# A change to a kernel

A Trainium2 kernel in raw Bass. Each change is traced through the code before it is run; then its result is given, and at the end why.

## The inputs

From the reference program:

~~~python
kernel_name = 'mk_gnn_resnorm_d4_gnn_r8_b7a13d'
~~~

The reference program's inputs, by name, type and shape:

~~~text
x: float32 [6250, 256]
src: int32 [100000]
dst: int32 [100000]
L0_gnn_W1: float32 [256, 128]
L0_gnn_b1: float32 [128]
L0_gnn_W2: float32 [128, 64]
L0_gnn_b2: float32 [64]
L0_gnn_W3: float32 [64, 32]
L0_gnn_b3: float32 [32]
L0_gnn_W4: float32 [32, 64]
L0_gnn_b4: float32 [64]
L0_gnn_W5: float32 [64, 128]
L0_gnn_b5: float32 [128]
L0_gnn_W6: float32 [128, 256]
L0_gnn_b6: float32 [256]
L1_gnn_W: float32 [256, 256]
L1_gnn_b: float32 [256]
L2_gnn_Wq: float32 [256, 256]
L2_gnn_Wk: float32 [256, 256]
L2_gnn_Wv: float32 [256, 256]
L2_gnn_Wo_w: float32 [256, 256]
L2_gnn_Wo_b: float32 [256]
L2_gnn_ln1_g: float32 [256]
L2_gnn_ln1_b: float32 [256]
L2_gnn_ln2_g: float32 [256]
L2_gnn_ln2_b: float32 [256]
L2_gnn_ffn_w1: float32 [256, 512]
L2_gnn_ffn_b1: float32 [512]
L2_gnn_ffn_w2: float32 [512, 256]
L2_gnn_ffn_b2: float32 [256]
L3_gnn_W: float32 [256, 256]
L3_gnn_att_src: float32 [256]
L3_gnn_att_dst: float32 [256]
L3_gnn_bias: float32 [256]
L3_gnn_W_ih: float32 [1024, 256]
L3_gnn_W_hh: float32 [1024, 256]
~~~

## The kernel

This version passes the check below. Parts that the changes do not touch are left out, as marked.

~~~python
from contextlib import ExitStack
import concourse.bass as bass
from concourse import mybir
F32 = mybir.dt.float32
I32 = mybir.dt.int32
BF16 = mybir.dt.bfloat16
ALU = mybir.AluOpType
ACT = mybir.ActivationFunctionType
AX = mybir.AxisListType
DVE = mybir.EngineType.DVE
PE = mybir.EngineType.PE
ds = bass.ds
P = 128
N = 6250
E = 100000
D = 256
TILES = -(-N // P)
TP = TILES + TILES % 2
NP = TP * P
CHUNKS = -(-E // P)
U = 16
HALF = U // 2
TURNS = -(-(CHUNKS + TILES - 1) // U)
VISITS = TURNS * U
VT = -(-(VISITS + U) // P) * P
VB = VT // P
CROWS = CHUNKS + 2
NO_NODE = 1 << 20
HEADS = 8
HD = D // HEADS
EC, EP = 800, 125
SUM_BANKS = 4
SBANK = 4
BIAS_W = {"L0_gnn_b1": 128, "L0_gnn_b2": 64, "L0_gnn_b3": 32, "L0_gnn_b4": 64, "L0_gnn_b5": 128,
          "L0_gnn_b6": 256, "L1_gnn_b": 256, "L2_gnn_Wo_b": 256, "L2_gnn_ln1_g": 256, "L2_gnn_ln1_b": 256,
          "L2_gnn_ln2_g": 256, "L2_gnn_ln2_b": 256, "L2_gnn_ffn_b2": 256, "L3_gnn_bias": 256}
EPS = 1e-5
class Steps:
    def __init__(self, eng, sem):
        self.eng, self.sem, self.base, self.n, self.i, self.per = eng, sem, 0, 0, None, 0
    def link(self, ins):
        ins.then_inc(self.sem, 1)
        self.n += 1
        self.eng.wait_ge(self.sem, self.base + self.n if self.i is None else self.i * self.per + (self.base + self.n))
    def enter(self, i, per):
        self.base += self.n
        self.i, self.per, self.n = i, per, 0
    def leave(self, turns):
        assert self.n == self.per, (self.n, self.per)
        self.base += self.per * turns
        self.n, self.i = 0, None
def build_program(nc, a, out, last_stage=99):
    ctx = ExitStack()
    with ctx:
        def sb(name, shape, dt=F32):
            return ctx.enter_context(nc.sbuf_tensor(name, shape, dt))
        def sem(name):
            return ctx.enter_context(nc.semaphore(name))
        X = sb("X", [P, TP * D])
        ACC = sb("ACC", [P, TP * (D + HEADS)])
        S = sb("S", [P, (VISITS + HALF) * HEADS])
        ring = sb("ring", [P, U, D])
        idx_tab = sb("idx_tab", [P, VT], I32)
        idx_now = sb("idx_now", [P, U], I32)
        dloc = sb("dloc", [P, VT])
        dlast = sb("dlast", [P, VT])
        tile_of = sb("tile_of", [1, VT], I32)
        dis = sb("dis", [P, TP])
        onehot = sb("onehot", [P, U, P])
        iota = sb("iota", [P, P])
        ident = sb("ident", [P, P + 1])
        ones = sb("ones", [P, P])
        onehotT = sb("onehotT", [P, 2, HALF, P])
        message = sb("message", [P, 4, D])
        early = message[:, :, :].rearrange("p u d -> p (u d)")
        W1 = early[:, 0:256].rearrange("p (k n) -> p k n", k=2)
        W6 = early[:, 256:512]
        early_bias = {"L0_gnn_b1": early[:, 512:640], "L0_gnn_b5": early[:, 640:768], "L0_gnn_b6": early[:, 768:1024]}
        bias = {n: early_bias[n] if n in early_bias else sb("bc_" + n, [P, w]) for n, w in BIAS_W.items()}
        Wqkv = S[:, 1100:1100 + 6 * D].rearrange("p (w k n) -> p w k n", w=3, k=2)
        weight = sb("weight", [P, 2, HALF * HEADS])
        minus = sb("minus", [P, 2, HALF * HEADS])
        node_max = sb("node_max", [P, TP * HEADS])
        node_src = sb("node_src", [P, TP])
        node_e = sb("node_e", [P, TP, 2])
        src_now = sb("src_now", [P, U])
        small = sb("small", [P, 64])
        moments = sb("moments", [P, TP, 6])
        mean = sb("mean", [P, TP])
        rstd = sb("rstd", [P, TP])
        tmp2 = sb("tmp2", [P, TP])
        shift = sb("shift", [P, TP])
        root = sb("root", [P, TP])
# ... lines 94 to 102 left out
        def accv(lo, n, dt=F32, p=P):
            v = ACC[0:p, lo:lo + n]
            return v if dt == F32 else v.bitcast(dt)
# ... lines 106 to 145 left out
        bank = [ctx.enter_context(nc.psum_tensor(f"bank{i}", [P, 512], F32)) for i in range(8)]
        edges_d = nc.dram_tensor("edges_d", (CROWS, 2 * P), I32).ap()
        widths = [128, 64, 32, 32, 64, 128, 256]
        tables = [nc.dram_tensor(f"table{p}", (NP, w), F32).ap() for p, w in enumerate(widths)]
        k_table = nc.dram_tensor("k_table", (NP, D), F32).ap()
        v_table = nc.dram_tensor("v_table", (NP, D), F32).ap()
        xp_table = nc.dram_tensor("xp_table", (NP, D), F32).ap()
        src_table = nc.dram_tensor("src_table", (NP, 1), F32).ap()
        AW = D + HEADS
        GW = D + 1
        accoff = [0, 0, 0, 0, 1600, 4800, 0]
        def acc_tile(p, t):
            return ACC[:, ds(t * widths[p] + accoff[p], widths[p])]
# ... lines 159 to 179 left out
        sums_ready = sem("sums_ready")
        sums_added = sem("sums_added")
        rows_used = sem("rows_used")
# ... lines 183 to 187 left out
        kv_out = sem("kv_out")
# ... lines 189 to 203 left out
        weights_minus = sem("weights_minus")
        weights_ready = sem("weights_ready")
        acc_zero = sem("acc_zero")
        parts_set = sem("parts_set")
        parts_joined = sem("parts_joined")
# ... lines 209 to 227 left out
        d_pre = sem("d_pre")
# ... lines 229 to 236 left out
        def setup_sync(sp):
# ... lines 238 to 249 left out
            for k, name in enumerate(("L3_gnn_att_src", "L3_gnn_att_dst")):
                sp.dma_start(att[:, 2 * k:2 * k + 2], a[name].rearrange("(o p) -> p o", p=P),
                             allow_slow_non_contiguous=True).then_inc(natural_in, 16)
            full_t = N // P
            sp.dma_start(X[:, 0:full_t * D].rearrange("p (t d) -> p t d", d=D),
# ... lines 255 to 260 left out
            for dst, src in loads:
                sp.dma_start(dst, src, allow_slow_non_contiguous=True).then_inc(weights_in, 16)
            for name, w in BIAS_W.items():
                sp.dma_start(bias[name][:, :], a[name].rearrange("(o d) -> o d", o=1).to_broadcast([P, w])
# ... lines 265 to 271 left out
        def setup_pool(pool):
# ... lines 273 to 278 left out
            pool.memset(ident[:, :], 0.0).then_inc(consts_set, 1)
            pool.memset(ones[:, :], 1.0).then_inc(consts_set, 1)
            pool.memset(zero_b, 0.0).then_inc(consts_set, 1)
            pool.wait_ge(consts_set, 6)
# ... lines 283 to 296 left out
        def setup_tensor(pe):
# ... lines 298 to 322 left out
            pe.matmul(bank[3][0:TILES, 0:P], zero_b[:, 0:TILES], zero_b, start=False, stop=True,
                      skip_group_check=True).then_inc(setup_pe, 1)
            pe.wait_ge(setup_dve, 2)
            pe.transpose(bank[4][:, 0:TILES], hist, ident[0:TILES, 0:TILES]).then_inc(setup_pe, 1)
            pe.matmul(bank[5][0:TILES - 1, 0:1], tri[0:TILES, 0:TILES - 1], small[0:TILES, 20:21], start=True,
                      stop=True).then_inc(setup_pe, 1)
            pe.wait_ge(setup_dve, 4)
            for k in range(VB):
# ... lines 331 to 350 left out
        def setup_scalar(act):
            act.sem_inc(d_evac, 2)
            act.sem_inc(ot_copied, 2)
            act.sem_inc(src_copied, 2)
            for n, (dst, _) in enumerate(nat_blocks):
                act.wait_ge(weight_turned, n + 1)
                act.copy(dst, bank[n % 2][:, 0:P]).then_inc(weight_copied, 1)
            act.wait_ge(weight_turned, len(nat_blocks) + 1)
            act.copy(L3T[:, :, D:D + 2], bank[2][:, 0:4].rearrange("p (b k) -> p b k", b=2)).then_inc(weight_copied, 1)
        roots = [0, 0]
        def inverse_root(v, st, x, tmp, n):
            y = tmp2[:, 0:n]
            v.sem_inc(root_asked, 1)
            roots[0] += 1
            v.wait_ge(root_taken, roots[0])
            st.link(v.reciprocal(tmp, tmp))
            st.link(v.tensor_tensor(y, tmp, tmp, ALU.mult))
            st.link(v.tensor_tensor(y, y, x, ALU.mult))
            st.link(v.tensor_scalar(y, y, -0.5, 1.5, ALU.mult, ALU.add))
            st.link(v.tensor_tensor(x, y, tmp, ALU.mult))
        def take_root(act, x, tmp):
            roots[1] += 1
            act.wait_ge(root_asked, roots[1])
            act.activation(tmp, x, ACT.Sqrt).then_inc(root_taken, 1)
        def setup_vector(v, st):
# ... lines 376 to 445 left out
            st.link(v.tensor_scalar(dlast[:, :], dlast[:, :], -1.0, None, ALU.add))
        def gather_rows(pool, g, table, w, used, base, stored, stored_sem=table_out):
            with pool.Fori(0, TURNS) as i:
                for h in range(2):
                    pool.wait_ge(used, i * U + (base + h * HALF + HALF))
                    pool.tensor_copy(idx_now[:, h * HALF:(h + 1) * HALF],
                                     idx_tab[:, ds(i * U + h * HALF, HALF)]).then_inc(idx_copied, 1)
                    pool.wait_ge(idx_copied, i * 2 + (g * 2 * TURNS + h + 1))
                    pool.wait_ge(stored_sem, stored)
                    pool.sem_inc(gathers_asked, 1)
                    for j in range(h * HALF, (h + 1) * HALF):
                        nc.gpsimd.indirect_dma_start(ring[:, j, 0:w], None, table,
                                                     bass.IndirectOffsetOnAxis(idx_now[:, j:j + 1], 0)
                                                     ).then_inc(rows_in[j], 16)
        def load_tiles(eng, regs, i, lo, n):
            eng.load(regs[0:n], tile_of[0:1, ds(i * U + lo, n)])
            return [eng.snap(r, min_val=0, max_val=TILES - 1) for r in regs[0:n]]
        def sum_tensor(pe, p, g, m, oh_base):
            w = widths[p]
            with pe.Fori(0, TURNS) as i:
                for j in range(U):
                    pe.wait_ge(rows_in[j], i * 16 + 16 * (g * TURNS + 1))
                    pe.wait_ge(onehot_ready, i * U + (oh_base + j + 1))
                    pe.wait_ge(sums_added, i * U + (m * VISITS + j + 1))
                    pe.matmul(bank[SBANK + j % SUM_BANKS][:, 0:w], onehot[:, j, :], ring[:, j, 0:w], start=True,
                              stop=True).then_inc(sums_ready, 1)
        def build_onehot(v, i, j, ahead, table=None):
            v.tensor_scalar(onehot[:, (j + ahead) % U, :], iota[:, :], (dloc if table is None else table)[:, ds(i * U + j + ahead, 1)],
                            None, ALU.is_equal).then_inc(onehot_ready, 1)
        def sum_vector(v, p, m, regs):
            w = widths[p]
            for j in range(HALF):
                build_onehot(v, 0, j, 0)
            with v.Fori(0, TURNS) as i:
                tile = load_tiles(v, regs, i, 0, U)
                for j in range(U):
                    build_onehot(v, i, j, HALF)
                    v.wait_ge(sums_ready, i * U + (U + m * VISITS + j + 1))
                    v.wait_ge(sums_added, i * U + (SUM_BANKS + m * VISITS + j))
                    acc = acc_tile(p, tile[j])
                    v.tensor_tensor(acc, acc, bank[SBANK + j % SUM_BANKS][:, 0:w], ALU.add).then_inc(sums_added, 1)
        def dense_tensor(pe, q, w_in, weights, w_out):
            kb = -(-w_in // P)
# ... lines 489 to 506 left out
        def bring(eng, q, src, w, given=None, base=0):
            with eng.Fori(0, TP // 2) as i:
                for u in range(2):
                    eng.wait_ge(d_turned, i * 2 + (q * TP + 2))
                    if given is not None:
                        eng.wait_ge(given, i * 2 + (base + u + 1))
                    eng.tensor_copy(pre[:, u, 0:w], src(i * 2 + u)).then_inc(d_pre, 1)
        def dense_scalar(act, q, w_in, func):
            kb = -(-w_in // P)
            kw = min(w_in, P)
            with act.Fori(0, TP // 2) as i:
                for u in range(2):
                    act.wait_ge(d_turned, i * 2 + (q * TP + u + 3))
                    act.wait_ge(d_product, i * 2 + (q * TP + 2))
                    act.activation(turned[0:kw, u, 0:kb, :], bank[u][0:kw, 0:kb * P].rearrange("p (k n) -> p k n", k=kb),
                                   func).then_inc(d_evac, 1)
        def table_sync(sp, done, base, table, w, off, sem_out):
            with sp.Fori(0, TP // 2) as i:
                sp.wait_ge(done, i * 2 + (base + 2))
                sp.dma_start(table[ds(i * 2 * P, 2 * P), :].rearrange("(t p) d -> p t d", p=P),
                             ACC[:, ds(i * 2 * w + off, 2 * w)].rearrange("p (t d) -> p t d", t=2)).then_inc(sem_out, 16)
        def acc_of(p):
            return lambda t: acc_tile(p, t)
        def x_of(t):
            return X[:, ds(t * D, D)]
        def col(tab, t, w=1):
            return tab[:, ds(t * w, w)]
# ... lines 534 to 546 left out
        def after(v, st, q, per, post, pre_=None):
            with v.Fori(0, TP // 2) as i:
                st.enter(i, per)
                if pre_ is not None:
                    for u in range(2):
                        pre_(i * 2 + u, u)
                for u in range(2):
                    v.wait_ge(d_product, i * 2 + (q * TP + u + 3))
                    post(i * 2 + u, u)
                st.leave(TP // 2)
        def scaled_layer_in(v, p, bname):
            w = widths[p]
            def f(t, u):
                v.scalar_tensor_tensor(out=pre[:, u, 0:w], in0=acc_tile(p, t), scalar=col(dis, t), in1=bias[bname][:, :],
                                       op0=ALU.mult, op1=ALU.add).then_inc(d_pre, 1)
            return f
        def product_scaled(v, p):
            def f(t, u):
                v.tensor_scalar(acc_tile(p, t), bank[2 + u][:, 0:widths[p]], col(dis, t), None, ALU.mult).then_inc(d_post, 1)
            return f
        def product_biased(v, st, p, bname):
            w = widths[p]
            def f(t, u):
                st.link(v.scalar_tensor_tensor(out=mid[:, u, 0:w], in0=bank[2 + u][:, 0:w], scalar=col(dis, t),
                                               in1=bias[bname][:, :], op0=ALU.mult, op1=ALU.add))
                v.tensor_scalar(acc_tile(p, t), mid[:, u, 0:w], 0.0, col(dis, t), ALU.max, ALU.mult).then_inc(d_post, 1)
            return f
        def residual_in(v, st, bname, relu):
            def f(t, u):
                st.link(v.scalar_tensor_tensor(out=mid[:, u, :], in0=bank[2 + u][:, 0:D], scalar=col(dis, t),
                                               in1=bias[bname][:, :], op0=ALU.mult, op1=ALU.add))
                if relu:
                    st.link(v.tensor_scalar(mid[:, u, :], mid[:, u, :], 0.0, None, ALU.max))
                st.link(v.tensor_tensor(x_of(t), mid[:, u, :], x_of(t), ALU.add))
                v.bn_stats(col(moments[:, :, :].rearrange("p t s -> p (t s)"), t, 6), x_of(t)).then_inc(d_post, 1)
            return f
        def norm_x(v, st, q):
            v.wait_ge(d_post, q * TP + 2)
            norm_factors(v, st)
            with v.Fori(0, TP // 2) as i:
                for u in range(2):
                    t = i * 2 + u
                    v.tensor_scalar(x_of(t), x_of(t), col(rstd, t), col(shift, t), ALU.mult, ALU.add).then_inc(x_ready, 1)
        def scale_rows(act, p, sem_done):
            with act.Fori(0, TP // 2) as i:
                for u in range(2):
                    t = i * 2 + u
                    act.wait_ge(x_ready, t + 1)
                    act.activation(acc_tile(p, t), x_of(t), ACT.Copy, scale=col(dis, t)).then_inc(sem_done, 1)
        def twice_scaled(v, st, p, bname, sem_done):
            w = widths[p]
            with v.Fori(0, TP // 2) as i:
                st.enter(i, 2)
                for u in range(2):
                    t = i * 2 + u
                    st.link(v.scalar_tensor_tensor(out=mid[:, u, 0:w], in0=acc_tile(p, t), scalar=col(dis, t),
                                                   in1=bias[bname][:, :], op0=ALU.mult, op1=ALU.add))
                    v.tensor_scalar(acc_tile(p, t), mid[:, u, 0:w], col(dis, t), None, ALU.mult).then_inc(sem_done, 1)
                st.leave(TP // 2)
        OH_SUM = VISITS + HALF
        OH_TWO = VISITS + U
        OT_PASS = 2 * (2 * TURNS + 1)
        h3_done = sem("h3_done")
        t7_done = sem("t7_done")
        def turn_onehots(pe, i, h, o, r, hh):
            for q in range(2):
                pe.wait_ge(onehot_ready, i * U + (o + h * HALF + 4 * q + 4))
                pe.wait_ge(ot_copied, i * 4 + (r * OT_PASS + 2 * h + q + 1))
                for c in range(4):
                    t = pe.transpose(bank[q][:, c * P:(c + 1) * P], onehot[:, hh * HALF + 4 * q + c, :], ident[:, 0:P])
                t.then_inc(ot_turned, 1)
        def copy_turned(act, i, h, r, m, hh):
            for q in range(2):
                act.wait_ge(ot_turned, i * 4 + (r * OT_PASS + 2 * h + q + 1))
                act.wait_ge(sums_ready, i * U + (m * VISITS + h * HALF + HALF))
                act.copy(onehotT[:, hh, 4 * q:4 * q + 4, :], bank[q][:, :].rearrange("p (c n) -> p c n", c=4)
                         ).then_inc(ot_copied, 1)
        def score_tensor(pe, o, r, m, regs):
            turn_onehots(pe, 0, 0, o, r, 0)
            with pe.Fori(0, TURNS) as i:
                for h in range(2):
                    turn_onehots(pe, i, h + 1, o, r, 1 - h)
                    tile = load_tiles(pe, regs, i, h * HALF, HALF)
                    for j in range(HALF):
                        if j % 4 == 0:
                            pe.wait_ge(ot_copied, i * 4 + (r * OT_PASS + 2 * h + j // 4 + 3))
                        pe.wait_ge(rows_used, i * U + (h * HALF + j + U - 3))
                        pe.matmul(bank[SBANK + j % SUM_BANKS][:, 0:D], onehotT[:, h, j, :],
                                  ACC[:, ds(tile[j] * D, D)], start=True, stop=True).then_inc(sums_ready, 1)
        def score_scalar(act, r, m):
            copy_turned(act, 0, 0, r, m, 0)
            with act.Fori(0, TURNS) as i:
                for h in range(2):
                    copy_turned(act, i, h + 1, r, m, 1 - h)
        def score_vector(v, g, m):
            for j in range(U):
                build_onehot(v, 0, j, 0)
            with v.Fori(0, TURNS) as i:
                for j in range(U):
                    v.wait_ge(sums_ready, i * U + (U + m * VISITS + j + 1))
                    v.wait_ge(rows_in[j], i * 16 + 16 * (g * TURNS + 1))
                    v.tensor_tensor(message[:, j % 2, :], bank[SBANK + j % SUM_BANKS][:, 0:D], ring[:, j, :],
                                    ALU.mult).then_inc(rows_used, 1)
                    build_onehot(v, i, j, U)
                    v.wait_ge(rows_used, i * U + (U + j + 1))
                    v.tensor_reduce(S[:, ds(i * (U * HEADS) + j * HEADS, HEADS)],
                                    message[:, j % 2, :].rearrange("p (h d) -> p h d", h=HEADS), AX.X,
                                    ALU.add).then_inc(scores_done, 1)
        def running_max(v, st, run_, dst_, tmp_):
            k = 1
            while k < P:
                st.link(v.tensor_tensor(tmp_[:, :, k:P], dst_[:, :, k:P], dst_[:, :, 0:P - k], ALU.is_equal))
                st.link(v.tensor_tensor(tmp_[:, :, k:P], tmp_[:, :, k:P], run_[:, :, 0:P - k], ALU.mult))
                st.link(v.tensor_tensor(run_[:, :, k:P], run_[:, :, k:P], tmp_[:, :, k:P], ALU.max))
                k *= 2
        def blocks(x):
            return x.rearrange("p (b n) -> p b n", n=P)
        GROUP = 4 * P // HEADS
        GROUPS = VISITS // GROUP
# ... lines 666 to 678 left out
        def segment_scalar(act):
            act.wait_ge(scores_done, VISITS)
            with act.Fori(0, GROUPS) as g:
                act.copy(st_s, S[:, ds(g * 512, 512)]).then_inc(hs_s, 1)
                act.wait_ge(hs_turned, g + 2)
                act.copy(run, bank[0][:, :]).then_inc(hs_run, 1)
                act.wait_ge(hs_back, g + 1)
                act.copy(ACC[:, ds(g * 512, 512)], bank[2][:, :]).then_inc(hs_out, 1)
        def segment_pool(pool):
            pool.wait_ge(scores_done, VISITS)
            with pool.Fori(0, GROUPS) as g:
                pool.wait_ge(hs_turned, g + 1)
                pool.tensor_copy(st_d.rearrange("p (v h) -> p v h", h=HEADS),
                                 dloc[:, ds(g * GROUP, GROUP)].unsqueeze(2).to_broadcast([P, GROUP, HEADS])
                                 ).then_inc(hs_d, 1)
        def segment_vector(v, st):
            with v.Fori(0, GROUPS) as g:
                st.enter(g, 22)
                v.wait_ge(hs_run, g + 1)
                st.link(v.tensor_copy(run_dst, bank[1][:, :]))
                running_max(v, st, blocks(run), blocks(run_dst), blocks(run_tmp))
                v.tensor_copy(small[:, 30:31], run[:, 0:1]).then_inc(hs_done, 1)
                st.leave(GROUPS)
        def sweep_tensor(pe, o, s, w, src):
            with pe.Fori(0, TURNS) as i:
                for h in range(2):
                    pe.wait_ge(sweep_max, i * U + (s * VISITS + h * HALF + HALF))
                    for j in range(HALF):
                        pe.wait_ge(onehot_ready, i * U + (o + h * HALF + j + 1))
                        t = pe.matmul(bank[h][:, j * w:(j + 1) * w], onehot[:, h * HALF + j, :],
                                      src[:, ds(i * (U * w) + (h * HALF + j) * w, w)], start=True, stop=True)
                    t.then_inc(sweep_ready, 1)
        def sweep_vector(v, s, w, dst, regs):
            part = [dst[:, 0:TP * w]] + [ringf[:, 2560 + k * TP * HEADS:2560 + k * TP * HEADS + TP * w] for k in range(3)]
            for k in range(1, 4):
                v.memset(part[k], 0.0).then_inc(parts_set, 1)
            v.wait_ge(parts_set, 3 * (s + 1))
            for j in range(HALF):
                build_onehot(v, 0, j, 0, dlast)
            with v.Fori(0, TURNS) as i:
                tile = load_tiles(v, regs, i, 0, U)
                for h in range(2):
                    for j in range(HALF):
                        build_onehot(v, i, h * HALF + j, HALF, dlast)
                    v.wait_ge(sweep_ready, i * 2 + (s * 2 * TURNS + h + 1))
                    for j in range(HALF):
                        v.wait_ge(sweep_max, i * U + (U + s * VISITS + h * HALF + j - 3))
                        m = part[j % 4][:, ds(tile[h * HALF + j] * w, w)]
                        v.tensor_tensor(m, m, bank[h][:, j * w:(j + 1) * w], ALU.max).then_inc(sweep_max, 1)
        def join_parts(v, st, s, w, dst):
            v.wait_ge(sweep_max, U + (s + 1) * VISITS)
            for k in range(3):
                st.link(v.tensor_tensor(dst[:, 0:TP * w], dst[:, 0:TP * w],
                                        ringf[:, 2560 + k * TP * HEADS:2560 + k * TP * HEADS + TP * w], ALU.max))
        EXPAND_AT, MINUS_AT = 2, 6
        def expand(pe, i, h, r, b, w, nodes, regs, hh):
            tile = load_tiles(pe, regs, i, h * HALF, HALF)
            pe.wait_ge(ot_copied, i * 4 + (r * OT_PASS + 2 * h + 4))
            pe.wait_ge(weights_minus, i * 2 + (b * (2 * TURNS + 1) + h + 1))
            for j in range(HALF):
                t = pe.matmul(bank[2 + hh][:, j * w:(j + 1) * w], onehotT[:, hh, j, :], nodes[:, ds(tile[j] * w, w)],
                              start=True, stop=True)
            t.then_inc(expand_ready, 1)
        def weighted_tensor(pe, o, r, b, w, nodes, regs, main):
            turn_onehots(pe, 0, 0, o, r, 0)
            expand(pe, 0, 0, r, b, w, nodes, regs, 0)
            with pe.Fori(0, TURNS) as i:
                for h in range(2):
                    turn_onehots(pe, i, h + 1, o, r, 1 - h)
                    for j in range(HALF):
                        if j == EXPAND_AT:
                            expand(pe, i, h + 1, r, b, w, nodes, regs, 1 - h)
                        main(pe, i, h, j)
        def attention_main(pe, i, h, j):
            k = h * HALF + j
            pe.wait_ge(rows_used, i * U + (U + VISITS + k + 1))
            pe.wait_ge(sums_added, i * U + (7 * VISITS + k + 1))
            s = bank[SBANK + j % SUM_BANKS]
            pe.matmul(s[:, 0:D], onehot[:, k, :], message[:, j % 4, :], start=True, stop=True)
            pe.matmul(s[:, D:AW], onehot[:, k, :], weight[:, h, j * HEADS:(j + 1) * HEADS], start=True,
                      stop=True).then_inc(sums_ready, 1)
        def gat_main(pe, i, h, j):
            k = h * HALF + j
            pe.wait_ge(rows_in[k], i * 16 + 16 * (10 * TURNS + 1))
            pe.wait_ge(scaled_ready, i * U + (k + 1))
            pe.wait_ge(sums_added, i * U + (8 * VISITS + k + 1))
            s = bank[SBANK + j % SUM_BANKS]
            scaled = message[:, j % 4, 0:P]
            pe.matmul(s[:, 0:D], scaled, ring[:, k, :], start=True, stop=True)
            pe.matmul(s[:, D:GW], scaled, ones[:, 0:1], start=True, stop=True).then_inc(sums_ready, 1)
        def weighted_scalar(act, r, m, b, n):
            def exps(i, h, hh):
                act.wait_ge(weights_minus, i * 2 + (b * (2 * TURNS + 1) + h + 3))
                act.activation(weight[:, hh, 0:n], minus[:, hh, 0:n], ACT.Exp).then_inc(weights_ready, 1)
            copy_turned(act, 0, 0, r, m, 0)
            exps(0, 0, 0)
            with act.Fori(0, TURNS) as i:
                for h in range(2):
                    copy_turned(act, i, h + 1, r, m, 1 - h)
                    exps(i, h + 1, 1 - h)
        def attention_minus(v, st, i, h, hh):
            v.wait_ge(expand_ready, i * 2 + (h + 1))
            x = minus[:, hh, :]
            st.link(v.tensor_tensor(x, S[:, ds(i * (U * HEADS) + h * HALF * HEADS, HALF * HEADS)],
                                    bank[2 + hh][:, 0:HALF * HEADS], ALU.subtract))
            v.tensor_scalar(x, x, 0.0, None, ALU.min).then_inc(weights_minus, 1)
        def gat_minus(v, st, i, h, hh):
            v.wait_ge(expand_ready, i * 2 + (2 * TURNS + 1 + h + 1))
            x = minus[:, hh, 0:HALF]
            got = bank[2 + hh][:, 0:2 * HALF].rearrange("p (v k) -> p v k", k=2)
            st.link(v.tensor_tensor(x, asrc[:, ds(i * U + h * HALF, HALF)], got[:, :, 0], ALU.add))
            st.link(v.scalar_tensor_tensor(out=x, in0=x, scalar=0.2, in1=x, op0=ALU.mult, op1=ALU.max))
            st.link(v.tensor_tensor(x, x, got[:, :, 1], ALU.subtract))
            v.tensor_scalar(x, x, 0.0, None, ALU.min).then_inc(weights_minus, 1)
        def weighted_vector(v, st, b, m, aw, minus_, steps, prepare, regs):
            for j in range(U):
                build_onehot(v, 0, j, 0)
            minus_(v, st, 0, 0, 0)
            with v.Fori(0, TURNS) as i:
                st.enter(i, 2 * steps)
                tile = load_tiles(v, regs, i, 0, U)
                def add(k):
                    v.wait_ge(sums_ready, i * U + (U + m * VISITS + k + 1))
                    v.wait_ge(sums_added, i * U + (SUM_BANKS + (7 + b) * VISITS + k))
                    acc = ACC[:, ds(tile[k] * aw, aw)]
                    v.tensor_tensor(acc, acc, bank[SBANK + k % SUM_BANKS][:, 0:aw], ALU.add).then_inc(sums_added, 1)
                    build_onehot(v, i, k, U)
                for h in range(2):
                    v.wait_ge(weights_ready, i * 2 + (b * (2 * TURNS + 1) + h + 1))
                    for j in range(HALF):
                        prepare(v, i, h, j)
                        if j >= 2:
                            add(h * HALF + j - 2)
                        if j == MINUS_AT:
                            minus_(v, st, i, h + 1, 1 - h)
                    add(h * HALF + HALF - 2)
                    add(h * HALF + HALF - 1)
                st.leave(TURNS)
        def weigh_rows(v, i, h, j):
            k = h * HALF + j
            v.wait_ge(rows_in[k], i * 16 + 16 * (8 * TURNS + 1))
            v.tensor_tensor(message[:, j % 4, :].rearrange("p (h d) -> p h d", h=HEADS),
                            ring[:, k, :].rearrange("p (h d) -> p h d", h=HEADS),
                            weight[:, h, j * HEADS:(j + 1) * HEADS].unsqueeze(2).to_broadcast([P, HEADS, HD]),
                            ALU.mult).then_inc(rows_used, 1)
        def weigh_onehot(v, i, h, j):
            k = h * HALF + j
            v.tensor_scalar(message[:, j % 4, 0:P], onehot[:, k, :], weight[:, h, j:j + 1], None, ALU.mult
                            ).then_inc(scaled_ready, 1)
        SCALE = float(HD) ** -0.5
        kv_stage = S[:, 0:1024].rearrange("p (k u d) -> p k u d", k=2, u=2)
        def qkv_vector(v, q):
            with v.Fori(0, TP // 2) as i:
                v.wait_ge(kv_out, i * 32 + 32)
                for u in range(2):
                    v.wait_ge(d_product, i * 2 + (q * TP + u + 3))
                    v.tensor_scalar(ACC[:, ds(i * (2 * D) + u * D, D)], bank[2 + u][:, 0:D], SCALE, None,
                                    ALU.mult).then_inc(kv_ready, 1)
                    v.tensor_copy(kv_stage[:, 0, u, :], bank[2 + u][:, D:2 * D]).then_inc(kv_ready, 1)
                    v.tensor_copy(kv_stage[:, 1, u, :], bank[4 + u][:, 0:D]).then_inc(d_post, 1)
        def kv_sync(sp, q):
            sp.sem_inc(kv_out, 32)
            with sp.Fori(0, TP // 2) as i:
                sp.wait_ge(d_post, i * 2 + (q * TP + 4))
                sp.wait_ge(kv_ready, i * 4 + 4)
                for k, table in enumerate((k_table, v_table)):
                    sp.dma_start(table[ds(i * 2 * P, 2 * P), :].rearrange("(t p) d -> p t d", p=P),
                                 kv_stage[:, k]).then_inc(kv_out, 16)
        def y_of(t):
            return ACC[:, ds(t * D, D)]
        moments_f = moments[:, :, :].rearrange("p t s -> p (t s)")
        def attention_out(v, st, q):
            with v.Fori(0, TP // 2) as i:
                st.enter(i, 6)
                for u in range(2):
                    t = i * 2 + u
                    rec = small[:, 32 + 8 * u:40 + 8 * u]
                    st.link(v.tensor_scalar(rec, ACC[:, ds(t * AW + D, HEADS)], 1e-8, None, ALU.add))
                    st.link(v.reciprocal(rec, rec))
                    v.tensor_tensor(pre[:, u, :].rearrange("p (h d) -> p h d", h=HEADS),
                                    ACC[:, ds(t * AW, D)].rearrange("p (h d) -> p h d", h=HEADS),
                                    rec.unsqueeze(2).to_broadcast([P, HEADS, HD]), ALU.mult).then_inc(d_pre, 1)
                for u in range(2):
                    t = i * 2 + u
                    v.wait_ge(d_product, i * 2 + (q * TP + u + 3))
                    st.link(v.tensor_tensor(mid[:, u, :], bank[2 + u][:, 0:D], bias["L2_gnn_Wo_b"][:, :], ALU.add))
                    v.tensor_tensor(y_of(t), mid[:, u, :], x_of(t), ALU.add).then_inc(y_ready, 1)
                    v.wait_ge(y_ready, t + 1)
                    v.bn_stats(col(moments_f, t, 6), y_of(t)).then_inc(d_post, 1)
                st.leave(TP // 2)
        def norm_gain(v, st, t, u, src, gain, offset):
            st.link(v.tensor_scalar(mid[:, u, :], src, col(rstd, t), col(shift, t), ALU.mult, ALU.add))
            st.link(v.tensor_tensor(mid[:, u, :], mid[:, u, :], gain, ALU.mult))
        def norm_y(v, st, q):
            v.wait_ge(d_post, q * TP + 2)
            norm_factors(v, st)
            with v.Fori(0, TP // 2) as i:
                st.enter(i, 4)
                for u in range(2):
                    t = i * 2 + u
                    norm_gain(v, st, t, u, y_of(t), bias["L2_gnn_ln1_g"][:, :], None)
                    v.tensor_tensor(y_of(t), mid[:, u, :], bias["L2_gnn_ln1_b"][:, :], ALU.add).then_inc(y_ready, 1)
                st.leave(TP // 2)
# ... lines 882 to 903 left out
        def ffn_scalar(act, q):
            with act.Fori(0, TP // 2) as i:
                for u in range(2):
                    act.wait_ge(d_turned, i * 2 + (q * TP + u + 3))
                    act.wait_ge(d_product, i * 2 + (q * TP + 2))
                    act.copy(turned[:, u], bank[u][:, 0:D].rearrange("p (k n) -> p k n", k=2)).then_inc(d_evac, 1)
                for u in range(2):
                    act.wait_ge(h_product, i * 2 + (u + 1))
                    for f in range(4):
                        t = act.activation(hidden[:, u, f, :], bank[2 + u][:, f * P:(f + 1) * P], ACT.Gelu,
                                           bias=fb1[:, f:f + 1])
                    t.then_inc(h_done, 1)
        def ffn_vector(v, st, q):
            with v.Fori(0, TP // 2) as i:
                st.enter(i, 4)
                for u in range(2):
                    t = i * 2 + u
                    v.wait_ge(d_product, i * 2 + (q * TP + u + 3))
                    st.link(v.tensor_tensor(mid[:, u, :], bank[4 + u][:, 0:D], bias["L2_gnn_ffn_b2"][:, :], ALU.add))
                    st.link(v.tensor_tensor(y_of(t), mid[:, u, :], y_of(t), ALU.add))
                    v.bn_stats(col(moments_f, t, 6), y_of(t)).then_inc(d_post, 1)
                st.leave(TP // 2)
# ... lines 926 to 937 left out
        def xp_vector(v, q):
            with v.Fori(0, TP // 2) as i:
                for u in range(2):
                    t = i * 2 + u
                    v.wait_ge(d_product, i * 2 + (q * TP + u + 3))
                    v.tensor_copy(ACC[:, ds(t * GW, D)], bank[2 + u][:, 0:D])
                    v.tensor_copy(node_src[:, ds(t, 1)], bank[2 + u][:, D:D + 1])
                    v.tensor_copy(node_e[:, :, :].rearrange("p t k -> p (t k)")[:, ds(t * 2, 1)],
                                  bank[2 + u][:, D + 1:D + 2]).then_inc(d_post, 1)
        def xp_sync(sp, q):
            with sp.Fori(0, TP // 2) as i:
                sp.wait_ge(d_post, i * 2 + (q * TP + 4))
                sp.dma_start(xp_table[ds(i * 2 * P, 2 * P), :].rearrange("(t p) d -> p t d", p=P),
                             ACC[:, ds(i * 2 * GW, 2 * GW)].rearrange("p (t d) -> p t d", t=2)[:, :, 0:D]).then_inc(xp_out, 16)
            sp.wait_ge(src_rows_ready, 1)
            sp.dma_start(src_table.rearrange("(t p) o -> t (p o)", p=P), src_rows).then_inc(src_out, 16)
        def gather_sources(pool, g):
            with pool.Fori(0, TURNS) as i:
                for h in range(2):
                    pool.wait_ge(src_copied, i * 2 + (h + 1))
                    pool.tensor_copy(idx_now[:, h * HALF:(h + 1) * HALF],
                                     idx_tab[:, ds(i * U + h * HALF, HALF)]).then_inc(idx_copied, 1)
                    pool.wait_ge(idx_copied, i * 2 + (g * 2 * TURNS + h + 1))
                    pool.wait_ge(src_out, 16)
                    pool.sem_inc(gathers_asked, 1)
                    for j in range(h * HALF, (h + 1) * HALF):
                        nc.gpsimd.indirect_dma_start(src_now[:, j:j + 1], None, src_table,
                                                     bass.IndirectOffsetOnAxis(idx_now[:, j:j + 1], 0)
                                                     ).then_inc(rows_in[j], 16)
        def copy_sources(act, g):
            with act.Fori(0, TURNS) as i:
                for h in range(2):
                    for j in range(h * HALF, (h + 1) * HALF):
                        act.wait_ge(rows_in[j], i * 16 + 16 * (g * TURNS + 1))
                    act.copy(asrc[:, ds(i * U + h * HALF, HALF)], src_now[:, h * HALF:(h + 1) * HALF]).then_inc(src_copied, 1)
        def least_tensor(pe):
            pe.wait_ge(src_up, 1)
            pe.transpose(bank[0][0:TP, 0:P], node_src[:, :], ident[:, 0:P]).then_inc(src_turned, 1)
            pe.wait_ge(least_step, 1)
            pe.transpose(bank[2][0:1, 0:P], small[:, 50:51], ident[:, 0:P]).then_inc(least_turned, 1)
            pe.wait_ge(least_step, 2)
            pe.matmul(bank[3][:, 0:1], ones[0:1, :], small[0:1, 51:52], start=True, stop=True).then_inc(least_turned, 1)
        L3_GROUPS = [(0, 4), (4, VB - 4)]
        def gat_segment_tensor(pe):
# ... lines 982 to 994 left out
        def gat_segment_scalar(act):
            for g, (b0, nb) in enumerate(L3_GROUPS):
                act.wait_ge(hs_turned, GROUPS + g + 2)
                act.copy(run[:, 0:nb * P], bank[0][:, 0:nb * P]).then_inc(hs_run, 1)
                act.wait_ge(hs_back, GROUPS + g + 1)
                act.copy(run_src[:, b0 * P:(b0 + nb) * P], bank[2][:, 0:nb * P]).then_inc(hs_out, 1)
        def gat_segment_vector(v, st):
            for g, (b0, nb) in enumerate(L3_GROUPS):
                v.wait_ge(hs_run, GROUPS + g + 1)
                st.link(v.tensor_copy(run_dst[:, 0:nb * P], bank[1][:, 0:nb * P]))
                running_max(v, st, blocks(run[:, 0:nb * P]), blocks(run_dst[:, 0:nb * P]), blocks(run_tmp[:, 0:nb * P]))
                v.tensor_copy(small[:, 30:31], run[:, 0:1]).then_inc(hs_done, 1)
        def gat_maxima_before(v, st, q):
# ... lines 1008 to 1017 left out
            st.link(v.memset(asrc[:, VISITS:VT], 0.0))
            v.wait_ge(src_copied, 2 * TURNS + 2)
            v.tensor_scalar(asrc_up, asrc, small[:, 52:53], None, ALU.subtract).then_inc(src_up, 1)
        def gat_maxima_after(v, st):
            e_max, a_dst = node_e[:, :, 1], node_e[:, :, 0]
            st.link(v.tensor_scalar(node_max[:, 0:TP], node_max[:, 0:TP], small[:, 52:53], None, ALU.add))
            st.link(v.tensor_tensor(node_max[:, 0:TP], node_max[:, 0:TP], node_src[:, :], ALU.max))
            st.link(v.tensor_tensor(node_max[:, 0:TP], node_max[:, 0:TP], a_dst, ALU.add))
            st.link(v.scalar_tensor_tensor(out=e_max, in0=node_max[:, 0:TP], scalar=0.2, in1=node_max[:, 0:TP],
                                           op0=ALU.mult, op1=ALU.max))
            st.link(v.tensor_tensor(node_self, node_src[:, :], a_dst, ALU.add))
            st.link(v.scalar_tensor_tensor(out=node_self, in0=node_self, scalar=0.2, in1=node_self,
                                           op0=ALU.mult, op1=ALU.max))
            st.link(v.tensor_tensor(node_self, node_self, e_max, ALU.subtract))
            v.tensor_scalar(node_self, node_self, 0.0, None, ALU.min).then_inc(self_ready, 1)
            v.wait_ge(self_ready, 2)
            v.wait_ge(xp_out, 16 * (TP // 2))
            with v.Fori(0, TP) as t:
                v.tensor_scalar(ACC[:, ds(t * GW, D)], ACC[:, ds(t * GW, D)], node_self[:, ds(t, 1)], None, ALU.mult)
                v.tensor_copy(ACC[:, ds(t * GW + D, 1)], node_self[:, ds(t, 1)]).then_inc(acc_zero, 1)
        def gru_vector(v, st, q):
            with v.Fori(0, TP // 2) as i:
                st.enter(i, 6)
                for u in range(2):
                    t = i * 2 + u
                    rec = small[:, 32 + u:33 + u]
                    st.link(v.reciprocal(rec, ACC[:, ds(t * GW + D, 1)]))
                    v.scalar_tensor_tensor(out=pre[:, u, :], in0=ACC[:, ds(t * GW, D)], scalar=rec,
                                           in1=bias["L3_gnn_bias"][:, :], op0=ALU.mult, op1=ALU.add).then_inc(d_pre, 1)
                for u in range(2):
                    v.wait_ge(gates_ready, i * 2 + (u + 1))
                    v.tensor_tensor(mid[:, u, :], gates[:, u, 0, :], gates[:, u, 1, :], ALU.mult).then_inc(cell_ready, 1)
                for u in range(2):
                    t = i * 2 + u
                    v.wait_ge(cell_tanh, i * 2 + (u + 1))
                    st.link(v.tensor_tensor(mid[:, u, :], gates[:, u, 2, :], gates[:, u, 0, :], ALU.mult))
                    st.link(v.tensor_tensor(x_of(t), mid[:, u, :], x_of(t), ALU.add))
                    v.bn_stats(col(moments_f, t, 6), x_of(t)).then_inc(d_post, 1)
                st.leave(TP // 2)
        def gru_scalar(act, q):
            with act.Fori(0, TP // 2) as i:
                for u in range(2):
                    act.wait_ge(d_turned, i * 2 + (q * TP + u + 3))
                    act.wait_ge(d_product, i * 2 + (q * TP + 2))
                    act.activation(turned[:, u], bank[u][:, 0:D].rearrange("p (k n) -> p k n", k=2),
                                   ACT.Tanh).then_inc(d_evac, 1)
                for u in range(2):
                    act.wait_ge(d_product, i * 2 + (q * TP + u + 3))
                    act.wait_ge(d_post, i * 2 + (q * TP + 2))
                    act.activation(gates[:, u, 0, :], bank[2 + u][:, 0:D], ACT.Sigmoid)
                    act.activation(gates[:, u, 1, :], bank[2 + u][:, D:2 * D], ACT.Tanh)
                    act.activation(gates[:, u, 2, :], bank[4 + u][:, 0:D], ACT.Sigmoid).then_inc(gates_ready, 1)
                for u in range(2):
                    act.wait_ge(cell_ready, i * 2 + (u + 1))
                    act.activation(gates[:, u, 0, :], mid[:, u, :], ACT.Tanh).then_inc(cell_tanh, 1)
        @block.sync
        def _(sp):
# ... lines 1075 to 1082 left out
            kv_sync(sp, 7)
            sp.wait_ge(sums_added, SUM_BANKS + 8 * VISITS)
            sp.dma_start(fw1, a["L2_gnn_ffn_w1"].rearrange("(k p) n -> p k n", p=P)).then_inc(ffn_in, 16)
            sp.dma_start(fw2, a["L2_gnn_ffn_w2"].rearrange("(k p) n -> p k n", p=P)).then_inc(ffn_in, 16)
# ... lines 1087 to 1093 left out
        def _(pool):
            setup_pool(pool)
            pool.wait_ge(x_in, 32)
            bring(pool, 0, x_of, D)
            for p in range(7):
                gather_rows(pool, p, tables[p], widths[p], sums_ready, p * VISITS, 16 * (TP // 2) * (p + 1))
                if p >= 3:
                    pool.wait_ge(sums_added, SUM_BANKS + (p + 1) * VISITS)
                    bring(pool, p, acc_of(p), widths[p])
            bring(pool, 7, x_of, D, x_ready, TP)
            stored = 32 + 32 * (TP // 2)
            gather_rows(pool, 7, k_table, D, rows_used, 0, stored, kv_out)
            segment_pool(pool)
            pool.wait_ge(hs_out, GROUPS)
            pool.wait_ge(parts_joined, 1)
            gather_rows(pool, 8, v_table, D, rows_used, VISITS, stored, kv_out)
            bring(pool, 9, y_of, D, y_ready, TP)
            bring(pool, 10, x_of, D, x_ready, 2 * TP)
            gather_sources(pool, 9)
            pool.wait_ge(hs_out, GROUPS + len(L3_GROUPS))
            pool.wait_ge(parts_joined, 2)
            gather_rows(pool, 10, xp_table, D, sums_ready, 9 * VISITS, 16 * (TP // 2), xp_out)
        @block.tensor
        def _(pe):
            setup_tensor(pe)
            pe.wait_ge(weights_in, 16 * 8)
            pe.wait_ge(x_in, 32)
            pe.wait_ge(weight_copied, len(nat_blocks) + 1)
# ... lines 1122 to 1160 left out
        def _(act):
# ... lines 1162 to 1164 left out
            dense_scalar(act, 1, 128, ACT.Relu)
            dense_scalar(act, 2, 64, ACT.Relu)
            dense_scalar(act, 3, 32, ACT.Copy)
            dense_scalar(act, 4, 64, ACT.Copy)
            dense_scalar(act, 5, 128, ACT.Copy)
            take_root(act, rstd[:, :], root[:, :])
            scale_rows(act, 6, t7_done)
            dense_scalar(act, 6, 256, ACT.Copy)
            take_root(act, rstd[:, :], root[:, :])
            dense_scalar(act, 7, 256, ACT.Copy)
            score_scalar(act, 0, 7)
            segment_scalar(act)
            weighted_scalar(act, 1, 8, 0, HALF * HEADS)
            dense_scalar(act, 8, 256, ACT.Copy)
            take_root(act, rstd[:, :], root[:, :])
            ffn_scalar(act, 9)
            take_root(act, rstd[:, :], root[:, :])
            take_root(act, rstd[:, :], root[:, :])
            dense_scalar(act, 10, 256, ACT.Copy)
            copy_sources(act, 9)
            gat_segment_scalar(act)
            act.wait_ge(self_ready, 1)
            act.activation(node_self, node_self, ACT.Exp).then_inc(self_ready, 1)
            weighted_scalar(act, 2, 9, 1, HALF)
            gru_scalar(act, 11)
            take_root(act, rstd[:, :], root[:, :])
        @block.vector
        def _(v):
            st = Steps(v, vec)
            regs = [v.alloc_register(f"tile_reg{j}") for j in range(U)]
            setup_vector(v, st)
            v.wait_ge(bias_in, 16 * len(BIAS_W))
            after(v, st, 0, 0, product_scaled(v, 0))
            sum_vector(v, 0, 0, regs)
            after(v, st, 1, 0, product_scaled(v, 1), scaled_layer_in(v, 0, "L0_gnn_b1"))
            sum_vector(v, 1, 1, regs)
# ... lines 1201 to 1213 left out
            qkv_vector(v, 7)
            v.wait_ge(kv_out, 32 + 32 * (TP // 2))
            v.memset(node_max[:, :], 0.0)
            score_vector(v, 7, 7)
# ... lines 1218 to 1224 left out
            attention_out(v, st, 8)
            norm_y(v, st, 9)
            ffn_vector(v, st, 9)
            block_residual(v, st, 10)
            v.wait_ge(y_ready, 3 * TP)
            norm_x(v, st, 10)
            xp_vector(v, 10)
            gat_maxima_before(v, st, 11)
            gat_segment_vector(v, st)
            v.wait_ge(hs_out, GROUPS + len(L3_GROUPS))
            sweep_vector(v, 1, 1, node_max, regs)
            join_parts(v, st, 1, 1, node_max)
            v.sem_inc(parts_joined, 1)
            gat_maxima_after(v, st)
            weighted_vector(v, st, 1, 9, GW, gat_minus, 3, weigh_onehot, regs)
            gru_vector(v, st, 11)
            norm_x(v, st, 12)
_INS = ['x', 'src', 'dst', 'L0_gnn_W1', 'L0_gnn_b1', 'L0_gnn_W2', 'L0_gnn_b2', 'L0_gnn_W3', 'L0_gnn_b3',
        'L0_gnn_W4', 'L0_gnn_b4', 'L0_gnn_W5', 'L0_gnn_b5', 'L0_gnn_W6', 'L0_gnn_b6', 'L1_gnn_W', 'L1_gnn_b',
        'L2_gnn_Wq', 'L2_gnn_Wk', 'L2_gnn_Wv', 'L2_gnn_Wo_w', 'L2_gnn_Wo_b', 'L2_gnn_ln1_g', 'L2_gnn_ln1_b',
        'L2_gnn_ln2_g', 'L2_gnn_ln2_b', 'L2_gnn_ffn_w1', 'L2_gnn_ffn_b1', 'L2_gnn_ffn_w2', 'L2_gnn_ffn_b2',
        'L3_gnn_W', 'L3_gnn_att_src', 'L3_gnn_att_dst', 'L3_gnn_bias', 'L3_gnn_W_ih', 'L3_gnn_W_hh']
def kernel(**inputs):
    import numpy as _np
    import concourse.bacc as _bacc
# ... lines 1250 to 1253 left out
    for name in _INS:
        x = _np.ascontiguousarray(inputs[name])
        arrays[f"in_{name}_dram"] = x
        args[name] = nc.dram_tensor(f"in_{name}_dram", x.shape, _mybir.dt.from_np(x.dtype), kind="ExternalInput").ap()
    out = nc.dram_tensor("out_0_dram", (N, D), F32, kind="ExternalOutput").ap()
# ... lines 1259 to 1262 left out
~~~

## The check

Each version is built for the chip and then run in the instruction-level simulator with its race detector on. The run must end, and the outputs must be finite and agree with the reference within bounds. A version can fail by a data race, a semaphore race, a deadlock, NaN or inf, wrong values, a read of memory that it has not written, or a refusal by the build. The simulator fills memory that was never written with NaN and refuses most reads of bytes that still belong to an earlier tile. The race detector takes semaphore waits and drains, with what follows from them, as order. Queue order serves between TensorE's matmuls and transposes, except in the row-tile case below; on another engine it does not order a compute instruction's write after an earlier compute instruction's read, whatever the distance. It also counts as data races, when nothing orders them, two engines on one PSUM bank and 32-partition quadrant, reads included; two matmuls from different row tiles of one tiling mode into one bank and quadrant; and two Pool instructions in which different Q7 cores both read or both write the same 16 partitions, the cores being counted from each operand's start partition. A wait on an engine's compute instruction covers its earlier compute instructions. Most reads of SBUF or PSUM bytes last written under another tensor's name are refused, padding included.

## Change 1, to the kernel above

~~~diff
--- before.py
+++ after.py
@@ -59,7 +59,7 @@
         X = sb("X", [P, TP * D])
         ACC = sb("ACC", [P, TP * (D + HEADS)])
         S = sb("S", [P, (VISITS + HALF) * HEADS])
-        ring = sb("ring", [P, U, D])
+        ring = sb("ring", [P, U, D + HEADS])
         idx_tab = sb("idx_tab", [P, VT], I32)
         idx_now = sb("idx_now", [P, U], I32)
         dloc = sb("dloc", [P, VT])
@@ -78,7 +78,7 @@
         early_bias = {"L0_gnn_b1": early[:, 512:640], "L0_gnn_b5": early[:, 640:768], "L0_gnn_b6": early[:, 768:1024]}
         bias = {n: early_bias[n] if n in early_bias else sb("bc_" + n, [P, w]) for n, w in BIAS_W.items()}
         Wqkv = S[:, 1100:1100 + 6 * D].rearrange("p (w k n) -> p w k n", w=3, k=2)
-        weight = sb("weight", [P, 2, HALF * HEADS])
+        weight = sb("weight", [P, 2, HALF])
         minus = sb("minus", [P, 2, HALF * HEADS])
         node_max = sb("node_max", [P, TP * HEADS])
         node_src = sb("node_src", [P, TP])
@@ -645,7 +645,7 @@
                 for j in range(U):
                     v.wait_ge(sums_ready, i * U + (U + m * VISITS + j + 1))
                     v.wait_ge(rows_in[j], i * 16 + 16 * (g * TURNS + 1))
-                    v.tensor_tensor(message[:, j % 2, :], bank[SBANK + j % SUM_BANKS][:, 0:D], ring[:, j, :],
+                    v.tensor_tensor(message[:, j % 2, :], bank[SBANK + j % SUM_BANKS][:, 0:D], ring[:, j, 0:D],
                                     ALU.mult).then_inc(rows_used, 1)
                     build_onehot(v, i, j, U)
                     v.wait_ge(rows_used, i * U + (U + j + 1))
@@ -754,9 +754,7 @@
             pe.wait_ge(rows_used, i * U + (U + VISITS + k + 1))
             pe.wait_ge(sums_added, i * U + (7 * VISITS + k + 1))
             s = bank[SBANK + j % SUM_BANKS]
-            pe.matmul(s[:, 0:D], onehot[:, k, :], message[:, j % 4, :], start=True, stop=True)
-            pe.matmul(s[:, D:AW], onehot[:, k, :], weight[:, h, j * HEADS:(j + 1) * HEADS], start=True,
-                      stop=True).then_inc(sums_ready, 1)
+            pe.matmul(s[:, 0:AW], onehot[:, k, :], ring[:, k, :], start=True, stop=True).then_inc(sums_ready, 1)
         def gat_main(pe, i, h, j):
             k = h * HALF + j
             pe.wait_ge(rows_in[k], i * 16 + 16 * (10 * TURNS + 1))
@@ -764,12 +762,16 @@
             pe.wait_ge(sums_added, i * U + (8 * VISITS + k + 1))
             s = bank[SBANK + j % SUM_BANKS]
             scaled = message[:, j % 4, 0:P]
-            pe.matmul(s[:, 0:D], scaled, ring[:, k, :], start=True, stop=True)
-            pe.matmul(s[:, D:GW], scaled, ones[:, 0:1], start=True, stop=True).then_inc(sums_ready, 1)
-        def weighted_scalar(act, r, m, b, n):
+            pe.matmul(s[:, 0:GW], scaled, ring[:, k, 0:GW], start=True, stop=True).then_inc(sums_ready, 1)
+        def weighted_scalar(act, r, m, b):
             def exps(i, h, hh):
                 act.wait_ge(weights_minus, i * 2 + (b * (2 * TURNS + 1) + h + 3))
-                act.activation(weight[:, hh, 0:n], minus[:, hh, 0:n], ACT.Exp).then_inc(weights_ready, 1)
+                if b == 0:
+                    to = ring[:, hh * HALF:(hh + 1) * HALF, D:AW]
+                    x = minus[:, hh, :].rearrange("p (v h) -> p v h", h=HEADS)
+                else:
+                    to, x = weight[:, hh, :], minus[:, hh, 0:HALF]
+                act.activation(to, x, ACT.Exp).then_inc(weights_ready, 1)
             copy_turned(act, 0, 0, r, m, 0)
             exps(0, 0, 0)
             with act.Fori(0, TURNS) as i:
@@ -817,9 +819,8 @@
         def weigh_rows(v, i, h, j):
             k = h * HALF + j
             v.wait_ge(rows_in[k], i * 16 + 16 * (8 * TURNS + 1))
-            v.tensor_tensor(message[:, j % 4, :].rearrange("p (h d) -> p h d", h=HEADS),
-                            ring[:, k, :].rearrange("p (h d) -> p h d", h=HEADS),
-                            weight[:, h, j * HEADS:(j + 1) * HEADS].unsqueeze(2).to_broadcast([P, HEADS, HD]),
+            rows = ring[:, k, 0:D].rearrange("p (h d) -> p h d", h=HEADS)
+            v.tensor_tensor(rows, rows, ring[:, k, D:AW].unsqueeze(2).to_broadcast([P, HEADS, HD]),
                             ALU.mult).then_inc(rows_used, 1)
         def weigh_onehot(v, i, h, j):
             k = h * HALF + j
@@ -848,6 +849,7 @@
             return ACC[:, ds(t * D, D)]
         moments_f = moments[:, :, :].rearrange("p t s -> p (t s)")
         def attention_out(v, st, q):
+            v.wait_ge(weights_ready, 2 * TURNS + 1)
             with v.Fori(0, TP // 2) as i:
                 st.enter(i, 6)
                 for u in range(2):
@@ -1106,7 +1108,7 @@
             segment_pool(pool)
             pool.wait_ge(hs_out, GROUPS)
             pool.wait_ge(parts_joined, 1)
-            gather_rows(pool, 8, v_table, D, rows_used, VISITS, stored, kv_out)
+            gather_rows(pool, 8, v_table, D, sums_ready, 8 * VISITS, stored, kv_out)
             bring(pool, 9, y_of, D, y_ready, TP)
             bring(pool, 10, x_of, D, x_ready, 2 * TP)
             gather_sources(pool, 9)
@@ -1174,7 +1176,7 @@
             dense_scalar(act, 7, 256, ACT.Copy)
             score_scalar(act, 0, 7)
             segment_scalar(act)
-            weighted_scalar(act, 1, 8, 0, HALF * HEADS)
+            weighted_scalar(act, 1, 8, 0)
             dense_scalar(act, 8, 256, ACT.Copy)
             take_root(act, rstd[:, :], root[:, :])
             ffn_scalar(act, 9)
@@ -1185,7 +1187,7 @@
             gat_segment_scalar(act)
             act.wait_ge(self_ready, 1)
             act.activation(node_self, node_self, ACT.Exp).then_inc(self_ready, 1)
-            weighted_scalar(act, 2, 9, 1, HALF)
+            weighted_scalar(act, 2, 9, 1)
             gru_scalar(act, 11)
             take_root(act, rstd[:, :], root[:, :])
         @block.vector
@@ -1234,7 +1236,7 @@
             v.wait_ge(hs_out, GROUPS + len(L3_GROUPS))
             sweep_vector(v, 1, 1, node_max, regs)
             join_parts(v, st, 1, 1, node_max)
-            v.sem_inc(parts_joined, 1)
+            v.memset(ring[:, :, D:GW], 1.0).then_inc(parts_joined, 1)
             gat_maxima_after(v, st)
             weighted_vector(v, st, 1, 9, GW, gat_minus, 3, weigh_onehot, regs)
             gru_vector(v, st, 11)
~~~

### Trace

1. Hunks, in order.
- `ring` grows from `[P,16,256]` to `[P,16,264]`, so a slot's stride is 264.
- `weight` shrinks to `[P,2,8]`.
- `score_vector` slices `ring[:, j, 0:D]`.
- `attention_main`: one 264-wide matmul out of `ring` replaces two, which read `message` and `weight`.
- `gat_main`: one 257-wide matmul replaces 256 plus `ones`.
- `weighted_scalar`: for b=0, Exp writes `ring[:, half, D:AW]`; for b=1, `weight[:, hh, :]`.
- `weigh_rows`: multiplies in place in `ring`, with the weights in columns 256:264.
- `attention_out`: new `wait_ge(weights_ready, 2*TURNS+1)`.
- Gather 8 waits on `sums_ready` with base `8*VISITS` in place of `rows_used`.
- Two call sites lose argument `n`.
- The second `sem_inc(parts_joined)` becomes a memset of `ring[:, :, D:GW]` to 1.0 that carries the increment.

2. Numbers. TILES=49, TP=50, CHUNKS=782, TURNS=ceil(830/16)=52, VISITS=832, AW=264, GW=257. Space: `ring` gains 16·8·4=512 bytes per partition and `weight` loses 512−64=448, a net 64 bytes. The growth is small and the total has left-out terms, so no sum is formed.

3. Do the flat views through `ringf` still fit? The three parts reach 2560+3·400=3760, below the new 4224. The definition of `ringf` is among lines left out, as are the places of `pre`, `mid`, `fw1` and `fw2`; nothing is assumed about them. Flat offsets stay inside the tensor.

4. Operand rules. `s[:, 0:264]` is 1056 bytes of a 2048-byte bank, and `s[:, 0:257]` fits too. The Trainium skill's PSUM page limits a matmul output to one bank of 512 fp32, so both are legal. `start=True` clears the bank's bits and one matmul then writes every column that is read, so no accumulation is lost. In Exp, `to` is `[P,8,8]` and `x` is `minus` as `(v h)`, also `[P,8,8]`; column v·8+h lands in slot v, weight h, as `weigh_rows` expects.

5. Who writes columns 256:264 before the first matmul? `exps(0,0,0)` fills slots 0–7 and brings `weights_ready` to 1. The vector engine waits `i*2+h+1` = 1 before `weigh_rows` k=0. `exps(0,1,1)` fills slots 8–15 (count 2), awaited before h=1. PE waits `rows_used >= 16+832+k+1`, which the vector engine increments after its own wait, so the Exp is ordered before the PE read by transitivity. Gathers write only `0:w`=0:256, disjoint bytes.

6. Can an Exp overwrite weights that PE still reads? Take turn i, h=0: `exps(i,1,1)` writes slots 8–15, last read by PE in turn i−1, h=1. It waits `weights_minus` of that step, which comes from `minus_` at j==6, after `add(4)`. That add waited `sums_ready >= i*16+16+8*832+5`, visit 4 of turn i. Skill page on TensorE: matmuls complete in program order, so visits 8–15 of turn i−1 are finished. For h=1, `add(12)` covers slots 0–7 likewise. The vector engine's own reads feed those matmuls. Closed for a middle trip, and for the first since half 1 had no earlier matmul.

7. Last trip: `exps(51,2,0)` writes slots 0–7 for a turn that never comes. It follows `add(12)` of turn 51, hence after PE's slots 0–7. No matmul reads it. Is it ordered before later users of `ring`? Exps total 1+2·52=105, and the new wait in `attention_out` is exactly 105, so everything on the vector engine from there follows. Act's own `dense_scalar(8)` first waits `d_turned`, which follows `attention_out`'s `d_pre` and so the new wait. The sync engine loads `fw1`/`fw2` after `sums_added`, which does not cover this Exp; whether they lie in `ring` is in a left-out line, so the printed code shows no overlap.

8. First Exp against earlier contents: the flat scratch (`run`, `st_s`, parts) is used by PE, act and the vector engine in the segment and sweep steps. `exps(0,0,0)` waits for `minus_(0,0,0)`, which needs PE's `expand_ready` and follows `join_parts`, whose reads are linked. The lines between on the vector engine (1218–1224) are left out; the printed sweep chain gives PE and vector order.

9. Gather 8. `sums_ready` starts with U=16, as `sum_vector` shows by waiting `U + m*VISITS + j + 1`. After m=0..7 it is 16+8·832. Turn 0 waits 6656+8 and 6656+16: met, and `parts_joined` 1 is awaited first. Turn 1 half 0 waits 6656+24 = 16+6656+8: visits 0–7 of turn 0 multiplied, so in-place rows are no longer needed. Turn 51 half 1 waits for visits through 815, the previous turn's half. No cycle: a gather needs only matmuls one turn back. `idx_now` is safe, since those matmuls follow `rows_in`.

10. In-place `weigh_rows`: input and output patterns are identical, and the broadcast weights lie in other columns. It waits `rows_in[k]` before touching the slot. `rows_used` still counts 832 in this phase, so `attention_main`'s threshold is met. Dropping the `message` operand removes a reader; `message` is next written by `weigh_onehot`, many waits after the score reduces.

11. Memset of column 256 in 16 slots. Earlier readers: parts, read in linked `join_parts`; segment scratch, behind `hs_out >= GROUPS+2`; attention's matmuls, long drained through `sums_ready`. It covers the whole column, slots 0–15. Pool waits `parts_joined >= 2` before gather 10, so the increment arrives at completion and DMA writes 0:256 only. PE waits `scaled_ready` and `rows_in`, both later than the memset. Does an Exp clobber the ones? For b=1 Exp goes to `weight`, `[P,2,8]`, read as `weight[:, h, j:j+1]`. Values equal the old `ones[:, 0:1]` product.

12. Semaphore counts. `weights_ready` b=1 thresholds start at 105+1, unchanged. `sums_ready` has one increment per visit in both mains. `parts_joined` still gains one per step.

13. Weighing: no ordering gap, unwritten byte or wrong count appears in printed lines. The riskiest new access is the Exp into `ring[..., D:AW]` under PE's reads, closed by `add(h*HALF+j-2)` before `minus_` at j==6, with the trailing one closed by the wait for 105. The residue is overlays of `ring` in left-out lines. The forecast is a pass.

Verdict before the run: it passes the check (chance of passing: 77 in 100).

### Result

The version passed the check.

## Why change 1 passed

A near version failed with a data race:

~~~text
RaceCondition: Single-core race (core 0)
WRITE(ring) without proper synchronization with prior op WRITE(ring) which is Activation instruction #1038, but this WRITE is only synchronized with Activation instructions through #1037.
Prior Instruction I-5005 : ACT Activation wait:S[weights_minus]>=R[Activation_tmp_5002] out=[dt.float32@ring_set+256:[[4224, 128], [264, 8], [1, 8]]] in=[dt.float32@minus_set:[[128, 128], [1, 64]], 0, 1, 0] func=ActivationFunctionType.Exp  update:S[weights_ready]++1
[cut]
~~~

From that version to this one:

~~~diff
--- before.py
+++ after.py
@@ -850,4 +850,5 @@
         moments_f = moments[:, :, :].rearrange("p t s -> p (t s)")
         def attention_out(v, st, q):
+            v.wait_ge(weights_ready, 2 * TURNS + 1)
             with v.Fori(0, TP // 2) as i:
                 st.enter(i, 6)
~~~

The easiest break is the last Exp of the attention phase. In the last turn, `exps(i, h + 1, 1 - h)` with h=1 fills `ring[:, 0:HALF, D:AW]` for a turn that never comes. No matmul and no `weigh_rows` uses that result, so the weighting loop never waits for it. It is the 105th increment of `weights_ready`: 1 before the loop and 2·52 in it. The loop's last wait is 51·2+1+1 = 104.

`v.wait_ge(weights_ready, 2 * TURNS + 1)` in `attention_out` asks for 105. The near version lacks just this line. Its message names Activation #1038, an Exp to `ring_set+256` over 8 slots of stride 264, and a later write of `ring` synchronized only through #1037: one instruction short.

The later writer is cut. It is likely a Vector write at the start of `attention_out`, such as `pre`, if `pre` lies in `ring`; its definition is left out. After the first `d_product` wait, ACT's `d_evac` would already supply the order. In the passing kernel before the change, this Exp wrote `weight`, not `ring`.

The deciding rule, from the check and the message: a write needs a wait that covers the earlier write by another engine. The other new accesses are ordered by `weights_ready` and `weights_minus` inside the loop, and by `rows_in`, `rows_used`, `sums_ready`, `scaled_ready`, `hs_out` and `parts_joined`.

On a chip. No chip run of this version is shown, and a pass in the simulator leaves that open.

The trace in hindsight. The forecast was right. Step 7 decided it: it counted 1+2·52=105 exponentials, saw that the last has no reader, and tied it to the new wait, which the near version's race confirms. Steps 3 and 7 left the overlays of `ring` open, and step 8 rested partly on left-out Vector lines. For this program in the simulator, the pass settles them: the final Exp meets no unordered access, the FFN weight loads included.

To carry over. When a prefetching loop's output moves into a buffer that later phases reuse, count the producer's increments against the loop's last wait. An extra final write that nobody reads needs, off TensorE, a wait or drain that covers it, directly or through other engines, before the buffer's next use.
